# A change to a kernel

A Trainium2 kernel in raw Bass. Each change is traced through the code before it is run; then its result is given, and at the end why.

## The inputs

The reference program's inputs, by name, type and shape:

~~~text
x: float32 [6250, 64]
src: int32 [200000]
dst: int32 [200000]
edge_type_4: int32 [200000]
L1_gnn_lin_w: float32 [256, 64]
L1_gnn_attn_src: float32 [4, 64]
L1_gnn_attn_dst: float32 [4, 64]
L1_gnn_out_w: float32 [64, 256]
L1_gnn_out_b: float32 [64]
L1_gnn_ln_g: float32 [64]
L1_gnn_ln_b: float32 [64]
L2_gnn_W: float32 [64, 128]
L2_gnn_b: float32 [64]
L2_gnn_gamma: float32 [64]
L2_gnn_beta: float32 [64]
L3_gnn_r: float32 [4, 128, 64]
L3_gnn_a: float32 [4, 64]
L3_gnn_Wa_w: float32 [64, 128]
L3_gnn_Wa_b: float32 [64]
L3_gnn_lin_w: float32 [64, 128]
L3_gnn_lin_b: float32 [64]
~~~

## The kernel

This version passes the check below. Parts that the changes do not touch are left out, as marked.

~~~python
from contextlib import ExitStack
import numpy as np
import concourse.bass as bass
from concourse import mybir
F32 = mybir.dt.float32
BF16 = mybir.dt.bfloat16
F16 = mybir.dt.float16
I32 = mybir.dt.int32
U32 = mybir.dt.uint32
ALU = mybir.AluOpType
ACT = mybir.ActivationFunctionType
AX_X = mybir.AxisListType.X
P = 128
N = 6250
E = 200000
D = 64
H = 4
R = 4
WINDOWS = -(-N // P)
# ... lines 20 to 31 left out
WG = 7
NG = WINDOWS // WG
BANK = 512
AGG = D + 1
HA = H * D + H
# ... lines 37 to 50 left out
V_OUT_B, V_LN_G, V_LN_B, V_EDGE_B, V_GAMMA, V_BETA, V_A3, V_WA_B, V_LIN3_B = range(9)
# ... lines 52 to 56 left out
class Chain:
    def __init__(self, eng, sem, base=0):
        self.eng, self.sem, self.base, self.n = eng, sem, base, 0
    def __call__(self, ins):
        self.n += 1
        ins.then_inc(self.sem, 1)
        self.eng.wait_ge(self.sem, self.base + self.n)
# ... lines 64 to 79 left out
def build(nc, x_in, edges, order_src, weights, vectors, lin3, out):
    outer = ExitStack()
    with outer:
        def keep(name, shape, dt=F32):
            return outer.enter_context(nc.sbuf_tensor(name, shape, dt))
# ... lines 85 to 93 left out
        held = dram("held", (BATCHES * P, B * AGG), F32)
        score_flat = dram("score_flat", (KP, P), F32)
        weight_flat = dram("weight_flat", (KP, P), F32)
        X = keep("X", [P, WINDOWS * D])
# ... lines 98 to 100 left out
        ident = keep("ident", [P, P])
# ... lines 102 to 104 left out
        before = keep("before", [P, P], BF16)
# ... lines 106 to 117 left out
        PS = outer.enter_context(nc.psum_tensor("PS", [P, 8 * BANK], F32))
# ... lines 119 to 121 left out
        part1 = parts[:, 2 * WINDOWS * HA:2 * WINDOWS * HA + WINDOWS * 3 * H] \
            .rearrange("p (w c f) -> p w c f", c=3, f=H)
        X3 = X[:, :].rearrange("p (w d) -> p w d", d=D)
        sums_psum = PS[:, 0:NG * BANK].rearrange("p (k c) -> p k c", c=BANK)[:, :, 0:WG * AGG] \
            .rearrange("p k (j f) -> p k j f", f=AGG)
        def bank(b, n=1):
            return PS[:, b * BANK:(b + n) * BANK]
        def vec(i):
            return Vt[:, i * D:(i + 1) * D]
        def rows_of(t, w):
            return t.unsqueeze(1).to_broadcast([P, w, D])
# ... lines 133 to 135 left out
        def hold(eng, which, sem, value):
            eng.wait_ge(sem, value)
            eng.sem_inc(paces[which], 1)
# ... lines 139 to 146 left out
        class Phase:
# ... lines 148 to 154 left out
            def sb(self, name, shape, dt=F32):
                return self.ctx.enter_context(nc.sbuf_tensor(f"{self.name}_{name}", shape, dt))
            def sem(self, name):
                new = self.ctx.enter_context(nc.semaphore(f"{self.name}_{name}"))
                assert new.num not in spent
                spent.append(new.num)
                return new
# ... lines 162 to 185 left out
        def split3(link, src, hi, mid, low, rest):
            link(nc.vector.tensor_copy(hi, src))
            link(nc.vector.tensor_tensor(rest, src, hi, ALU.subtract))
            link(nc.vector.tensor_copy(mid, rest))
            link(nc.vector.tensor_tensor(rest, rest, mid, ALU.subtract))
            link(nc.vector.tensor_copy(low, rest))
        def gather_rows(pool, table, ring, idx_ready, ring_used, rows_in):
            def turn(t):
                for s in range(2):
                    b = t * 2 + s
                    ring_free(pool, ring_used, b)
                    hold(pool, "gpsimd", idx_ready, b + 1)
                    for u in range(B):
                        pool.indirect_dma_start(
                            out=ring(s, u), out_offset=None, in_=table,
                            in_offset=bass.IndirectOffsetOnAxis(ap=idx_now[:, s, u:u + 1], axis=0),
                        ).then_inc(rows_in[s], 16)
            over_turns(pool, turn)
        def load_keys(sp, flat, ring, b, s, ring_used, keys_in):
            ring_free(sp, ring_used, b)
            sp.dma_start(ring[:, s, :], flat.rearrange("k e -> (k e)").unsqueeze(0)
                         [:, bass.ds(b * BE, BE)].to_broadcast([P, BE])).then_inc(keys_in[s], 16)
        def part1_at(w, c):
            at = 2 * WINDOWS * HA
            return parts[:, bass.ds(w * (3 * H) + (at + c * H), H)]
        def part2_at(w, c):
            return parts[:, bass.ds(w * (3 * D) + c * D, D)]
        def put_indices(idx, b, s, idx_ready):
            nc.vector.tensor_copy(idx_now[:, s, :], idx[:, bass.ds(b * B, B)]).then_inc(idx_ready, 1)
        def one_hot_edges(OH, s, b, key=key):
            return nc.vector.tensor_tensor(
                OH[:, s], iotaF[:, :].unsqueeze(1).to_broadcast([P, B, P]),
                key[:, bass.ds(b * B, B)].unsqueeze(2).to_broadcast([P, B, P]), ALU.is_equal)
        def lower_parts(pool, T, MSG, hi_ready, rest_ready, mid_ready, msg_ready):
            def low(b, s):
                hold(pool, "gpsimd", mid_ready, b + 1)
                nc.gpsimd.tensor_tensor(MSG[:, s, 2], T[:, s], MSG[:, s, 1], ALU.subtract).then_inc(msg_ready, 1)
            def lower(b, s, n):
                hold(pool, "gpsimd", hi_ready, b + 1)
                nc.gpsimd.tensor_tensor(T[:, s], T[:, s], MSG[:, s, 0], ALU.subtract).then_inc(rest_ready, 1)
                if not (isinstance(b, int) and b == 0):
# ... lines 227 to 230 left out
        def load_places(eng, row, b, bound):
            name = str(eng.engine).split(".")[-1]
            if name not in place_regs:
                place_regs[name] = [eng.alloc_register(f"place_{name}_{u}") for u in range(B)]
            eng.load(place_regs[name], row[0:1, bass.ds(b * B, B)])
            return [eng.snap(r, min_val=0, max_val=bound) for r in place_regs[name]]
        A_MAX = (WINDOWS - 1) * AGG + (WINDOWS - 1) // WG * (BANK - WG * AGG)
# ... lines 238 to 243 stand in the diff
            with nc.Block() as block:
                @block.sync
                def _(sp):
                    sp.dma_start(X3, x_in.rearrange("(w p) d -> p w d", p=P)).then_inc(loaded, 16)
                    sp.dma_start(Wt[:, :], weights).then_inc(loaded, 16)
# ... lines 249 to 252 left out
                def _(pool):
# ... lines 254 to 259 left out
                    count(iotaT[:, :], [[P, R]], 1)
                @block.vector
                def _(dve):
                    nc.vector.memset(ones[:, :], 1.0)
                    dve.wait_ge(consts, 4)
                    nc.vector.tensor_scalar(ident[:, :], iotaF[:, :], iotaP[:, :], None, ALU.is_equal)
                    nc.vector.tensor_scalar(before[:, :], iotaF[:, :], iotaP[:, :], None, ALU.is_gt)
        with Phase("order") as ph:
# ... lines 268 to 287 left out
            def windows_of(s, b):
                return nc.vector.tensor_tensor(
                    OHW[:, s], iotaF[:, 0:OW].unsqueeze(1).to_broadcast([P, B, OW]),
                    win[:, bass.ds(b * B, B)].unsqueeze(2).to_broadcast([P, B, OW]), ALU.is_equal)
            with nc.Block() as block:
# ... lines 293 to 300 left out
                def _(pool):
                    to = by_src.rearrange("t (e f) -> (t e) f", f=2)
                    def turn(t):
                        for s in range(2):
                            b = t * 2 + s
                            hold(pool, "gpsimd", place_ready, b + 1)
                            for u in range(B):
                                pool.indirect_dma_start(
                                    out=to, out_offset=bass.IndirectOffsetOnAxis(ap=idx_now[:, s, u:u + 1], axis=0),
                                    in_=pay_now[:, s, u, :], in_offset=None).then_inc(scattered[s], 16)
                    turn(0)
                    with pool.Fori(1, O_TURNS) as t:
# ... lines 313 to 316 left out
                def _(pe):
                    pe.wait_ge(rawf_ready, 1)
                    for f in range(2):
                        for g in range(GROUPS):
                            at = f * 4 * BANK + g * P
                            ins = nc.tensor.transpose(PS[:, at:at + P], rawf[:, f, g, :], ident[:, :])
                    ins.then_inc(columns, 1)
                    def count(t):
                        for s in range(2):
                            w = t * 2 + s
                            hold(pe, "tensor", in_window, w + 1)
                            for g in range(GROUPS):
                                ins = nc.tensor.matmul(PS[:, bass.ds(w + 5 * BANK, 1)], IN[:, s, g * P:(g + 1) * P],
                                                       ones[:, 0:1], start=(g == 0), stop=(g == GROUPS - 1))
                            ins.then_inc(counted, 1)
                    with pe.Fori(0, OW // 2) as t:
# ... lines 333 to 346 left out
                    with pe.Fori(1, O_TURNS) as t:
                        rank(t)
                @block.vector
                def _(dve):
                    link = Chain(dve, seq)
# ... lines 352 to 355 left out
                    link(nc.vector.tensor_copy(pay[:, :, 0], PS[:, 0:KP]))
                    link(nc.vector.tensor_copy(pay[:, :, 1], PS[:, 4 * BANK:4 * BANK + KP]))
# ... lines 358 to 377 left out
                    def place(t):
                        for s in range(2):
# ... lines 380 to 395 left out
                            nc.vector.tensor_copy(pay_now[:, s], pay[:, bass.ds(b * B, B), :]).then_inc(place_ready, 1)
# ... lines 397 to 403 left out
        def pair_up_in(ph, table, fields_n, interleaved, key, gather_idx, w_row, key_to, typed):
# ... lines 405 to 417 left out
            with nc.Block() as block:
# ... lines 419 to 425 left out
                def _(pool):
# ... lines 427 to 431 left out
                    for g in range(GROUPS):
                        pool.indirect_dma_start(
                            out=rows_i[:, g, :], out_offset=None, in_=table,
                            in_offset=bass.IndirectOffsetOnAxis(ap=tcol[:, g:g + 1], axis=0)).then_inc(rows_in, 16)
# ... lines 436 to 486 left out
            columns, taken, stored = ph.sem("columns"), ph.sem("taken"), ph.sem("stored")
            with nc.Block() as block:
                @block.sync
                def _(sp):
                    sp.wait_ge(rows_done, 1 + typed)
                    sp.dma_start(key_to.rearrange("(g p) e -> p g e", p=P), key_b[:, :, :]).then_inc(stored, 16)
                    if typed:
                        sp.dma_start(code_flat.rearrange("(g p) e -> p g e", p=P), code_h[:, :, :]).then_inc(stored, 16)
                    sp.wait_ge(stored, 16 + 16 * typed)
                @block.vector
                def _(dve):
                    link = Chain(dve, seq2)
# ... lines 499 to 519 left out
                    nc.vector.tensor_scalar(gather_idx, PS[:, 0:KP], float(NP - 1), None, ALU.min).then_inc(taken, 1)
                    dve.wait_ge(columns, 2)
                    link(nc.vector.tensor_tensor(key, PS[:, 4 * BANK:4 * BANK + KP], key, ALU.subtract))
                    link(nc.vector.tensor_scalar(key, key, -1.0, float(P), ALU.max, ALU.min))
                    if typed:
# ... lines 525 to 527 left out
                        dve.wait_ge(taken, 1)
                        dve.wait_ge(columns, 3)
                        link(nc.vector.scalar_tensor_tensor(row_idx[:, :], PS[:, 0:KP], float(NP), gather_idx,
                                                            ALU.mult, ALU.add))
                @block.tensor
                def _(pe):
                    pe.wait_ge(fields_ready, 1)
                    for f in range(fields_n):
                        if f == 2:
                            pe.wait_ge(taken, 1)
                        for g in range(GROUPS):
                            at = (f % 2) * 4 * BANK + g * P
                            ins = nc.tensor.transpose(PS[:, at:at + P], fields[:, f, g, :], ident[:, :])
# ... lines 541 to 547 left out
        with Phase("mean") as ph:
# ... lines 549 to 553 left out
            with nc.Block() as block:
# ... lines 555 to 558 left out
                def _(dve):
                    put_indices(src_idx, 0, 0, idx_ready)
                    put_indices(src_idx, 1, 1, idx_ready)
                    nc.vector.memset(PS[:, 0:NG * BANK], 0.0).then_inc(zeroed, 1)
# ... lines 563 to 581 left out
                                ins = add_up(pe, OH, s, u, at[u], G[:, s, u, :], AGG)
                            ins.then_inc(agg_done, 1)
                    over_turns(pe, turn)
        with Phase("node1") as ph:
            Y = ph.sb("Y", [P, WINDOWS * D])
# ... lines 587 to 600 stand in the diff
                def _(act):
                    take_root(act, tools, 1)
                    with act.Fori(0, NG) as g:
                        act.wait_ge(turned, g + 1)
                        nc.scalar.copy(XT[:, :], PS[0:D, 0:WG * P]).then_inc(xt_ready, 1)
                @block.vector
                def _(dve):
                    link = Chain(dve, seq)
                    link(nc.vector.tensor_copy(deg[:, :].rearrange("p (k j) -> p k j", j=WG), sums_psum[:, :, :, D]))
                    link(nc.vector.tensor_scalar(deg[:, :], deg[:, :], 1.0, None, ALU.max))
                    link(nc.vector.reciprocal(inv[:, :], deg[:, :]))
                    for k in range(NG):
                        ins = nc.vector.tensor_tensor(
                            Y3[:, k * WG:(k + 1) * WG, :], sums_psum[:, k, :, 0:D],
                            inv[:, k * WG:(k + 1) * WG].unsqueeze(2).to_broadcast([P, WG, D]), ALU.mult)
                    link(ins)
                    link(nc.vector.tensor_tensor(Y[:, :], Y[:, :], X[:, :], ALU.add))
                    layer_norm(dve, link, Y[:, :], X[:, :], tools, 1)
# ... lines 619 to 635 stand in the diff
                        sp.wait_ge(tab_ready, g + 1)
                        sp.dma_start(att_table[bass.ds(g * (WG * P), WG * P), :].rearrange("(j p) f -> p j f", p=P),
                                     TAB[:, :, :]).then_inc(stored, 16)
                    sp.wait_ge(stored, 16 * NG)
                @block.tensor
                def _(pe):
                    for c in range(2 * H):
                        h = c % H
                        ins = nc.tensor.matmul(bank(7)[0:D, c:c + 1],
                                               Wt[:, W_LIN1 + h * D:W_LIN1 + (h + 1) * D],
# ... lines 646 to 661 stand in the diff
            KEYS = ph.sb("KEYS", [P, 2, BE], BF16)
            OHT = ph.sb("OHT", [P, 2, B, P], BF16)
            AL = ph.sb("AL", [P, 2, B, H])
            MSG = ph.sb("MSG", [P, 2, B, HA])
            keys_in = [ph.sem(f"keys_in{s}") for s in range(2)]
# ... lines 667 to 672 left out
            with nc.Block() as block:
# ... lines 674 to 695 left out
                def _(dve):
                    put_indices(by_src_idx, 0, 0, idx_ready)
                    put_indices(by_src_idx, 1, 1, idx_ready)
                    def take_sums(b, u, places):
                        dve.wait_ge(agg_done, b * B + u + 1)
                        if not (isinstance(b, int) and b * B + u == 0):
                            dve.wait_ge(added, b * B + u)
                        to = sums1[:, bass.ds(places[u] * HA, HA)]
                        nc.vector.tensor_tensor(to, to, bank(sums_bank[u])[:, 0:HA], ALU.add).then_inc(added, 1)
                    def one_hot_half(b, s, half):
                        us = slice(half * B // 2, (half + 1) * B // 2)
                        return nc.vector.tensor_tensor(
                            OH[:, s, us], iotaF[:, :].unsqueeze(1).to_broadcast([P, B // 2, P]),
                            by_src_key[:, bass.ds(b * B + half * (B // 2), B // 2)].unsqueeze(2)
# ... lines 710 to 722 left out
                    def turn(t):
                        for s in range(2):
                            b = t * 2 + s
                            first = isinstance(b, int) and b == 0
                            link = Chain(dve, seq, b)
# ... lines 728 to 759 left out
                def _(pe):
# ... lines 761 to 769 left out
                    def sum_heads(b, s):
                        pe.wait_ge(oh_ready, b + 1)
                        for u in range(B):
# ... lines 773 to 778 left out
                            elif not (isinstance(b, int) and b == 0):
# ... lines 780 to 789 left out
        with Phase("node2") as ph:
# ... lines 791 to 794 left out
            stage = ph.sb("stage", [P, WG, H, D])
# ... lines 796 to 798 left out
            staged, turned, xt_ready = ph.sem("staged"), ph.sem("turned"), ph.sem("xt_ready")
            made, gseq, neg_ready, exp_ready = ph.sem("made"), ph.sem("gseq"), ph.sem("neg_ready"), ph.sem("exp_ready")
            with nc.Block() as block:
                @block.scalar
                def _(act):
                    with act.Fori(0, NG) as g:
                        for h in range(H):
                            act.wait_ge(turned, g * H + (h + 1))
                            nc.scalar.copy(XT[:, h, :], PS[0:D, (h % 3) * 2 * BANK:(h % 3) * 2 * BANK + WG * P]) \
                                .then_inc(xt_ready, 1)
# ... lines 809 to 813 left out
                def _(dve):
                    link = Chain(dve, seq)
# ... lines 816 to 822 left out
                    with dve.Fori(0, NG) as g:
                        w = bass.ds(g * WG, WG)
                        nc.vector.tensor_tensor(
                            stage[:, :, :, :], s4[:, w, :].rearrange("p w (h d) -> p w h d", d=D),
                            inv[:, w, :].unsqueeze(3).to_broadcast([P, WG, H, D]), ALU.mult).then_inc(staged, 1)
                        dve.wait_ge(made, g + 1)
                        nc.vector.tensor_tensor(Y3[:, w, :], bank(6)[:, 0:WG * D].rearrange("p (j d) -> p j d", d=D),
                                                rows_of(vec(V_OUT_B), WG), ALU.add).then_inc(gseq, 1)
                    dve.wait_ge(gseq, NG)
# ... lines 832 to 836 left out
                    link(nc.vector.tensor_tensor(Y[:, :], Y[:, :], X[:, :], ALU.add))
                    layer_norm(dve, link, Y[:, :], Y[:, :], tools, 1)
                    link(nc.vector.tensor_tensor(Y3, Y3, rows_of(vec(V_LN_G), WINDOWS), ALU.mult))
                    link(nc.vector.tensor_tensor(Y3, Y3, rows_of(vec(V_LN_B), WINDOWS), ALU.add))
                    link(nc.vector.tensor_tensor(Y[:, :], Y[:, :], X[:, :], ALU.add))
                    layer_norm(dve, link, Y[:, :], X[:, :], tools, 2)
                @block.tensor
                def _(pe):
# ... lines 845 to 850 left out
                    with pe.Fori(0, NG) as g:
                        hold(pe, "tensor", staged, g + 1)
                        for h in range(H):
                            if h == 3:
                                hold(pe, "tensor", xt_ready, g * H + 1)
                            for j in range(WG):
                                at = (h % 3) * 2 * BANK + j * P
                                ins = nc.tensor.transpose(PS[0:D, at:at + P], stage[:, j, h, :], ident[:, :])
                            ins.then_inc(turned, 1)
                        pe.wait_ge(xt_ready, g * H + H)
                        for j in range(WG):
                            for h in range(H):
                                ins = nc.tensor.matmul(bank(6)[:, j * D:(j + 1) * D], XT[:, h, j * P:(j + 1) * P],
                                                       C1[:, h, :], start=(h == 0), stop=(h == H - 1))
# ... lines 865 to 876 stand in the diff
            with nc.Block() as block:
                @block.sync
                def _(sp):
                    with sp.Fori(0, NG) as g:
                        sp.wait_ge(tab_ready, g + 1)
                        sp.dma_start(edge_table[bass.ds(g * (WG * P), WG * P), :].rearrange("(j p) f -> p j f", p=P),
                                     TAB[:, :, :]).then_inc(stored, 16)
                    sp.wait_ge(stored, 16 * NG)
                @block.scalar
                def _(act):
                    with act.Fori(0, NG) as g:
                        act.wait_ge(turned, g + 1)
                        nc.scalar.copy(XT[:, :], PS[0:D, 0:WG * P]).then_inc(xt_ready, 1)
                @block.vector
                def _(dve):
# ... lines 892 to 920 stand in the diff
            OHT = ph.sb("OHT", [P, 2, B, P], BF16)
            HS = ph.sb("HS", [P, 2, B, D])
            SQ = ph.sb("SQ", [P, 2, B, D])
            mom = ph.sb("mom", [D, 4])
# ... lines 925 to 927 left out
            stored = [ph.sem(f"stored{s}") for s in range(2)]
# ... lines 929 to 932 left out
            with nc.Block() as block:
# ... lines 934 to 937 left out
                def _(sp):
                    def turn(t):
# ... lines 940 to 942 left out
                        for s in range(2):
                            b = t * 2 + s
                            sp.wait_ge(h_ready, b + 1)
                            sp.dma_start(held[bass.ds(b * P, P), 0:B * D],
                                         HS[:, s].rearrange("p b d -> p (b d)")).then_inc(stored[s], 16)
                    over_turns(sp, turn)
                    for s in range(2):
                        sp.wait_ge(stored[s], 16 * TURNS)
# ... lines 951 to 962 left out
                def _(dve):
# ... lines 964 to 966 left out
                    def turn(t):
                        for s in range(2):
# ... lines 969 to 976 left out
                            if not (isinstance(b, int) and b < 2):
                                dve.wait_ge(summed, b - 1)
                                dve.wait_ge(stored[s], 16 * t)
# ... lines 980 to 983 left out
                    link = Chain(dve, seq)
# ... lines 985 to 994 left out
                    link(nc.vector.tensor_tensor(scale, bank(5)[:, D:2 * D], vec(V_GAMMA), ALU.mult))
                    link(nc.vector.tensor_tensor(shift, bank(5)[:, 0:D], scale, ALU.mult))
                    link(nc.vector.tensor_tensor(shift, vec(V_BETA), shift, ALU.subtract))
                @block.tensor
                def _(pe):
                    pe.wait_ge(zeroed, 1)
                    def turn(t):
                        for s in range(2):
# ... lines 1003 to 1011 left out
                            if not (isinstance(b, int) and b == 0):
                                sum_moments(b - 1, 1 - s)
                    def sum_moments(b, s):
                        pe.wait_ge(sq_ready, b + 1)
                        for u in range(B):
                            one = valid[:, bass.ds(b * B + u, 1)]
# ... lines 1018 to 1024 left out
                    for c in range(2):
                        ins = nc.tensor.matmul(bank(5)[:, c * D:(c + 1) * D], momb[:, c, :], ident[0:D, 0:D],
                                               start=True, stop=True)
                    ins.then_inc(spread, 1)
        with Phase("edge_b") as ph:
# ... lines 1030 to 1038 left out
            with nc.Block() as block:
                @block.sync
                def _(sp):
                    def load(b, s, n):
                        ring_free4(sp, mult, b)
                        sp.dma_start(HS[:, s].rearrange("p b d -> p (b d)"),
                                     held[bass.ds(b * P, P), 0:B * D]).then_inc(held_in[s], 16)
# ... lines 1046 to 1050 left out
                def _(act):
                    def mid(b, s):
                        act.wait_ge(rest_ready, b + 1)
                        nc.scalar.copy(MSG[:, s, 1], T[:, s]).then_inc(mid_ready, 1)
                    def part(b, s, n):
# ... lines 1056 to 1059 left out
                        if not (isinstance(b, int) and b == 0):
# ... lines 1061 to 1064 left out
                def _(dve):
                    nc.vector.memset(PS[:, 0:NG * BANK], 0.0).then_inc(zeroed, 1)
                    def norm(b, s, n):
                        dve.wait_ge(held_in[s], 16 * (n + 1))
                        ring_free4(dve, hi_ready, b)
                        nc.vector.tensor_tensor(NORMED[:, s], HS[:, s], rows_of(stat[:, 0:D], B),
# ... lines 1071 to 1074 left out
                        nc.vector.tensor_tensor(NORMED[:, s], NORMED[:, s], rows_of(stat[:, D:2 * D], B),
# ... lines 1076 to 1089 left out
        with Phase("node3") as ph:
# ... lines 1091 to 1095 left out
            with nc.Block() as block:
# ... lines 1097 to 1100 left out
                def _(dve):
                    link = Chain(dve, seq)
                    link(nc.vector.reciprocal(inv[:, :], deg[:, :]))
                    for k in range(NG):
                        ins = nc.vector.tensor_tensor(
                            Y3[:, k * WG:(k + 1) * WG, :], sums_psum[:, k, :, 0:D],
                            inv[:, k * WG:(k + 1) * WG].unsqueeze(2).to_broadcast([P, WG, D]), ALU.mult)
                    link(ins)
# ... lines 1109 to 1120 stand in the diff
            with nc.Block() as block:
                @block.sync
                def _(sp):
                    with sp.Fori(0, NG) as g:
                        sp.wait_ge(tab_ready, g * 4 + 4)
                        for r in range(R):
                            sp.dma_start(gate_table[bass.ds(g * (WG * P) + r * NP, WG * P), :]
                                         .rearrange("(j p) f -> p j f", p=P), TAB[:, :, r, :]).then_inc(stored, 16)
# ... lines 1129 to 1163 stand in the diff
                                                   Wt[:, W_DST3:W_DST3 + Q3], start=True, stop=True)
                        ins.then_inc(p_made, 1)
                        pe.wait_ge(p_taken, g + 1)
                        for j in range(WG):
# ... lines 1168 to 1173 stand in the diff
            OHT = ph.sb("OHT", [P, 2, R, BE], BF16)
            Z = ph.sb("Z", [P, 2, B, 2 * D])
            L = ph.sb("L", [P, 2, B, D])
            HS = ph.sb("HS", [P, 2, B, AGG])
            keys_in = [ph.sem(f"keys_in{s}") for s in range(2)]
            rows_in = [ph.sem(f"rows_in{s}") for s in range(2)]
            stored = [ph.sem(f"stored{s}") for s in range(2)]
# ... lines 1181 to 1183 left out
            with nc.Block() as block:
# ... lines 1185 to 1188 left out
                def _(sp):
                    for s in range(2):
                        load_keys(sp, code_flat, CODES, s, s, oht_ready, keys_in)
                    def turn(t):
                        for s in range(2):
# ... lines 1194 to 1196 left out
                            sp.dma_start(held[bass.ds(b * P, P), :],
                                         HS[:, s].rearrange("p b d -> p (b d)")).then_inc(stored[s], 16)
                    over_turns(sp, turn)
                    for s in range(2):
                        sp.wait_ge(stored[s], 16 * TURNS)
# ... lines 1202 to 1212 left out
                def _(dve):
# ... lines 1214 to 1217 left out
                    def one_hot_nodes(s):
                        for r in range(R):
# ... lines 1220 to 1224 left out
                    def turn(t):
                        for s in range(2):
                            b = t * 2 + s
                            link = Chain(dve, seq, b * 3)
                            if not (isinstance(b, int) and b == 0):
# ... lines 1230 to 1240 left out
                            link(nc.vector.tensor_tensor(L[:, s], L[:, s], rows_of(vec(V_A3), B), ALU.mult))
                            link(nc.vector.reduce_sum(score[:, bass.ds(b * B, B)], L[:, s], AX_X))
                            dve.wait_ge(gate_ready, b + 1)
                            if not (isinstance(b, int) and b < 2):
                                dve.wait_ge(stored[s], 16 * t)
# ... lines 1246 to 1249 left out
                def _(pe):
                    def turn(t):
                        for s in range(2):
# ... lines 1253 to 1256 left out
                            for u in range(B):
                                to = bank(2 * s + u // 4)[:, u % 4 * 2 * D:(u % 4 + 1) * 2 * D]
                                for c in range(3):
                                    mine = parts[:, bass.ds(at[u] * (3 * Q3) + c * Q3, Q3)] \
                                        .rearrange("p (k d) -> p k d", d=D)
                                    for r in range(R):
                                        ins = nc.tensor.matmul(
                                            to.rearrange("p (k d) -> p k d", d=D), OHT[:, s, r, u * P:(u + 1) * P],
                                            mine[:, 0:r + 2:r + 1, :], start=(c == 0 and r == 0),
                                            stop=(c == 2 and r == R - 1))
                            ins.then_inc(dst_done, 1)
                    over_turns(pe, turn)
        with Phase("softmax") as ph:
# ... lines 1270 to 1278 left out
            seq, turned, sr_ready, stored = ph.sem("seq"), ph.sem("turned"), ph.sem("sr_ready"), ph.sem("stored")
# ... lines 1280 to 1282 left out
            with nc.Block() as block:
                @block.sync
                def _(sp):
                    sp.dma_start(K16[:, :], key_flat.rearrange("(p j) e -> p (j e)", p=P)).then_inc(loaded, 16)
                    sp.wait_ge(sr_ready, 1)
                    sp.dma_start(score_flat.rearrange("(g p) e -> p g e", p=P), SR[:, :, :]).then_inc(stored, 16)
                    sp.wait_ge(stored, 16)
# ... lines 1290 to 1296 left out
                def _(act):
                    act.wait_ge(turned, 1)
                    nc.scalar.copy(SR[:, :, :].rearrange("p g e -> p (g e)"), PS[:, 0:KP]).then_inc(sr_ready, 1)
# ... lines 1300 to 1304 left out
                def _(pe):
                    for g in range(GROUPS):
                        ins = nc.tensor.transpose(PS[:, g * P:(g + 1) * P], score[:, g * P:(g + 1) * P], ident[:, :])
                    ins.then_inc(turned, 1)
# ... lines 1309 to 1369 left out
        with Phase("gate_b") as ph:
# ... lines 1371 to 1378 left out
            with nc.Block() as block:
                @block.sync
                def _(sp):
                    def load(b, s, n):
                        ring_free4(sp, weighed, b)
                        sp.dma_start(HS[:, s].rearrange("p b d -> p (b d)"),
                                     held[bass.ds(b * P, P), :]).then_inc(held_in[s], 16)
# ... lines 1386 to 1390 left out
                def _(act):
                    def mid(b, s):
                        act.wait_ge(rest_ready, b + 1)
                        nc.scalar.copy(MSG[:, s, 1], T[:, s]).then_inc(mid_ready, 1)
                    def part(b, s, n):
                        act.wait_ge(weighed, b + 1)
                        ring_free4(act, agg_done, b)
                        nc.scalar.copy(MSG[:, s, 0], T[:, s]).then_inc(hi_ready, 1)
# ... lines 1399 to 1403 left out
                def _(dve):
                    nc.vector.memset(PS[:, 0:NG * BANK], 0.0).then_inc(zeroed, 1)
# ... lines 1406 to 1427 left out
        with Phase("node4") as ph:
# ... lines 1429 to 1432 left out
            stage = ph.sb("stage", [P, WG, 2 * D])
            XT = ph.sb("XT", [P, WG * P])
            tools = norm_tools(ph)
            seq, staged, turned, xt_ready = ph.sem("seq"), ph.sem("staged"), ph.sem("turned"), ph.sem("xt_ready")
            made, gseq, x_ready, stored = ph.sem("made"), ph.sem("gseq"), ph.sem("x_ready"), ph.sem("stored")
            with nc.Block() as block:
                @block.sync
                def _(sp):
                    sp.wait_ge(x_ready, 1)
                    full = N // P
                    sp.dma_start(out[0:full * P, :].rearrange("(w p) d -> p w d", p=P),
                                 Y3[:, 0:full, :]).then_inc(stored, 16)
                    sp.dma_start(out[full * P:N, :], Y3[0:N - full * P, full, :]).then_inc(stored, 16)
                    sp.wait_ge(stored, 32)
                @block.scalar
                def _(act):
                    with act.Fori(0, NG) as g:
                        act.wait_ge(turned, g + 1)
                        nc.scalar.copy(XT[:, :], PS[:, 0:WG * P]).then_inc(xt_ready, 1)
                    take_root(act, tools, 1)
                @block.vector
                def _(dve):
# ... lines 1455 to 1463 left out
                    with dve.Fori(0, NG) as g:
                        w = bass.ds(g * WG, WG)
                        nc.vector.tensor_copy(stage[:, :, :], cat[:, w, :]).then_inc(staged, 1)
                        dve.wait_ge(made, g + 1)
                        nc.vector.tensor_tensor(Y3[:, w, :], bank(2)[:, 0:WG * D].rearrange("p (j d) -> p j d", d=D),
                                                rows_of(vec(V_LIN3_B), WG), ALU.add).then_inc(gseq, 1)
                    dve.wait_ge(gseq, NG)
# ... lines 1471 to 1473 left out
                    nc.vector.tensor_copy(X[:, 0:1], Y[:, 0:1]).then_inc(x_ready, 1)
                @block.tensor
                def _(pe):
                    with pe.Fori(0, NG) as g:
# ... lines 1478 to 1480 left out
                        ins.then_inc(turned, 1)
                        pe.wait_ge(xt_ready, g + 1)
# ... lines 1483 to 1485 left out
                        ins.then_inc(made, 1)
# ... lines 1487 to 1518 left out
~~~

## The check

Each version is built for the chip and then run in the instruction-level simulator with its race detector on. The run must end, and the outputs must be finite and agree with the reference within bounds. A version can fail by a data race, a semaphore race, a deadlock, NaN or inf, wrong values, a read of memory that it has not written, or a refusal by the build. The simulator fills memory that was never written with NaN and refuses most reads of bytes that still belong to an earlier tile.

## Change 1, to the kernel above

~~~diff
--- before.py
+++ after.py
@@ -238,6 +238,11 @@
         def add_up(pe, OH, s, u, a, rows, width):
             return nc.tensor.matmul(PS[:, bass.ds(a, width)], OH[:, s, u, :], rows, start=False,
                                     stop=True, skip_group_check=True)
+        def turn_x(g):
+            for j in range(WG):
+                ins = nc.tensor.transpose(PS[0:D, j * P:(j + 1) * P],
+                                          X[:, bass.ds(g * (WG * D) + j * D, D)], ident[:, :])
+            return ins
         with Phase("start") as ph:
             iotaP = ph.sb("iotaP", [P, 1])
             loaded, consts = ph.sem("loaded"), ph.sem("consts")
@@ -587,14 +592,13 @@
             Y3 = Y[:, :].rearrange("p (w d) -> p w d", d=D)
             inv = ph.sb("inv", [P, WINDOWS])
             WA = ph.sb("WA", [D, 2 * H])
-            stage = ph.sb("stage", [P, WG, D])
             XT = ph.sb("XT", [D, WG * P])
             TAB = ph.sb("TAB", [P, WG, D + H])
             rest = ph.sb("rest", [P, WG, H])
-            full = ph.sb("full", [P, WG, H])
+            a_dst = ph.sb("a_dst", [P, WG, H])
             tools = norm_tools(ph)
             seq, wa_done, wa_ready = ph.sem("seq"), ph.sem("wa_done"), ph.sem("wa_ready")
-            staged, turned, xt_ready, made = ph.sem("staged"), ph.sem("turned"), ph.sem("xt_ready"), ph.sem("made")
+            turned, xt_ready, made, taken = ph.sem("turned"), ph.sem("xt_ready"), ph.sem("made"), ph.sem("taken")
             gseq, tab_ready, stored = ph.sem("gseq"), ph.sem("tab_ready"), ph.sem("stored")
             with nc.Block() as block:
                 @block.scalar
@@ -619,17 +623,22 @@
                     nc.vector.memset(sums1[:, :], 0.0)
                     dve.wait_ge(wa_done, 1)
                     nc.vector.tensor_copy(WA[:, :], bank(7)[0:D, 0:2 * H]).then_inc(wa_ready, 1)
-                    with dve.Fori(0, NG) as g:
+                    def group(g):
                         gl = Chain(dve, gseq, g * 5)
-                        nc.vector.tensor_copy(stage[:, :, :], X3[:, bass.ds(g * WG, WG), :]).then_inc(staged, 1)
+                        w = bass.ds(g * WG, WG)
+                        if not isinstance(g, int):
+                            dve.wait_ge(stored, g * 16)
+                        nc.vector.tensor_copy(TAB[:, :, 0:D], X3[:, w, :])
                         dve.wait_ge(made, g + 1)
                         m3 = bank(2)[:, 0:WG * 2 * H].rearrange("p (j f) -> p j f", f=2 * H)
-                        nc.vector.tensor_copy(TAB[:, :, 0:D], stage[:, :, :])
                         nc.vector.tensor_copy(TAB[:, :, D:D + H], m3[:, :, 0:H]).then_inc(tab_ready, 1)
-                        w = bass.ds(g * WG, WG)
-                        split3(gl, m3[:, :, H:2 * H], part1[:, w, 0, :], part1[:, w, 1, :], part1[:, w, 2, :],
+                        nc.vector.tensor_copy(a_dst[:, :, :], m3[:, :, H:2 * H]).then_inc(taken, 1)
+                        dve.wait_ge(taken, g + 1)
+                        split3(gl, a_dst[:, :, :], part1[:, w, 0, :], part1[:, w, 1, :], part1[:, w, 2, :],
                                rest[:, :, :])
-                        dve.wait_ge(stored, g * 16 + 16)
+                    group(0)
+                    with dve.Fori(1, NG) as g:
+                        group(g)
                 @block.sync
                 def _(sp):
                     with sp.Fori(0, NG) as g:
@@ -646,16 +655,18 @@
                                                Wt[:, W_ATT + c:W_ATT + c + 1], start=True, stop=True)
                     ins.then_inc(wa_done, 1)
                     pe.wait_ge(wa_ready, 1)
-                    with pe.Fori(0, NG) as g:
-                        hold(pe, "tensor", staged, g + 1)
-                        for j in range(WG):
-                            ins = nc.tensor.transpose(PS[0:D, j * P:(j + 1) * P], stage[:, j, :], ident[:, :])
-                        ins.then_inc(turned, 1)
+                    def group(g):
+                        turn_x(g).then_inc(turned, 1)
                         pe.wait_ge(xt_ready, g + 1)
+                        if not isinstance(g, int):
+                            pe.wait_ge(taken, g)
                         for j in range(WG):
                             ins = nc.tensor.matmul(bank(2)[:, j * 2 * H:(j + 1) * 2 * H], XT[:, j * P:(j + 1) * P],
                                                    WA[:, :], start=True, stop=True)
                         ins.then_inc(made, 1)
+                    group(0)
+                    with pe.Fori(1, NG) as g:
+                        group(g)
         with Phase("attention") as ph:
             G = ph.sb("G", [P, 2, B, D + H])
             OH = ph.sb("OH", [P, 2, B, P])
@@ -865,12 +876,11 @@
                         ins.then_inc(made, 1)
         with Phase("tables2") as ph:
             WE = ph.sb("WE", [D, 2 * D])
-            stage = ph.sb("stage", [P, WG, D])
             XT = ph.sb("XT", [D, WG * P])
             TAB = ph.sb("TAB", [P, WG, D])
             full = ph.sb("full", [P, WG, D])
             rest = ph.sb("rest", [P, WG, D])
-            we_ready, staged, turned = ph.sem("we_ready"), ph.sem("staged"), ph.sem("turned")
+            we_ready, turned, taken = ph.sem("we_ready"), ph.sem("turned"), ph.sem("taken")
             xt_ready, made, gseq = ph.sem("xt_ready"), ph.sem("made"), ph.sem("gseq")
             tab_ready, stored = ph.sem("tab_ready"), ph.sem("stored")
             pq = PS[:, 2 * BANK:2 * BANK + WG * 2 * D].rearrange("p (j f) -> p j f", f=2 * D)
@@ -892,29 +902,36 @@
                     nc.vector.tensor_tensor(WE[:, 0:D], Wt[:, W_EDGE_I:W_EDGE_I + D], Wt[:, W_EDGE_J:W_EDGE_J + D],
                                             ALU.subtract).then_inc(we_ready, 1)
                     nc.vector.tensor_copy(WE[:, D:2 * D], Wt[:, W_EDGE_J:W_EDGE_J + D]).then_inc(we_ready, 1)
-                    with dve.Fori(0, NG) as g:
-                        gl = Chain(dve, gseq, g * 6)
+                    def group(g):
+                        gl = Chain(dve, gseq, g * 5)
                         w = bass.ds(g * WG, WG)
-                        nc.vector.tensor_copy(stage[:, :, :], X3[:, w, :]).then_inc(staged, 1)
                         dve.wait_ge(made, g + 1)
+                        if not isinstance(g, int):
+                            dve.wait_ge(stored, g * 16)
                         nc.vector.tensor_copy(TAB[:, :, :], pq[:, :, D:2 * D]).then_inc(tab_ready, 1)
-                        gl(nc.vector.tensor_tensor(full[:, :, :], pq[:, :, 0:D], rows_of(vec(V_EDGE_B), WG), ALU.add))
+                        nc.vector.tensor_tensor(full[:, :, :], pq[:, :, 0:D], rows_of(vec(V_EDGE_B), WG),
+                                                ALU.add).then_inc(taken, 1)
+                        dve.wait_ge(taken, g + 1)
                         split3(gl, full[:, :, :], part2[:, w, 0, :], part2[:, w, 1, :], part2[:, w, 2, :],
                                rest[:, :, :])
-                        dve.wait_ge(stored, g * 16 + 16)
+                    group(0)
+                    with dve.Fori(1, NG) as g:
+                        group(g)
                 @block.tensor
                 def _(pe):
                     pe.wait_ge(we_ready, 2)
-                    with pe.Fori(0, NG) as g:
-                        hold(pe, "tensor", staged, g + 1)
-                        for j in range(WG):
-                            ins = nc.tensor.transpose(PS[0:D, j * P:(j + 1) * P], stage[:, j, :], ident[:, :])
-                        ins.then_inc(turned, 1)
+                    def group(g):
+                        turn_x(g).then_inc(turned, 1)
                         pe.wait_ge(xt_ready, g + 1)
+                        if not isinstance(g, int):
+                            pe.wait_ge(taken, g)
                         for j in range(WG):
                             ins = nc.tensor.matmul(pq[:, j, :], XT[:, j * P:(j + 1) * P], WE[:, :],
                                                    start=True, stop=True)
                         ins.then_inc(made, 1)
+                    group(0)
+                    with pe.Fori(1, NG) as g:
+                        group(g)
         with Phase("edge_a") as ph:
             G = ph.sb("G", [P, 2, B, D])
             KEYS = ph.sb("KEYS", [P, 2, BE], BF16)
@@ -1109,12 +1126,11 @@
                     link(nc.vector.tensor_tensor(Y[:, :], Y[:, :], X[:, :], ALU.add))
                     layer_norm(dve, link, Y[:, :], X[:, :], tools, 1)
         with Phase("tables3") as ph:
-            stage = ph.sb("stage", [P, WG, D])
             XT = ph.sb("XT", [D, WG * P])
             TAB = ph.sb("TAB", [P, WG, R, T3])
             full = ph.sb("full", [P, WG, Q3])
             rest = ph.sb("rest", [P, WG, Q3])
-            staged, turned, xt_ready, p_made = ph.sem("staged"), ph.sem("turned"), ph.sem("xt_ready"), ph.sem("p_made")
+            turned, xt_ready, p_made = ph.sem("turned"), ph.sem("xt_ready"), ph.sem("p_made")
             p_taken, q_made, tab_ready, stored = ph.sem("p_taken"), ph.sem("q_made"), ph.sem("tab_ready"), ph.sem("stored")
             gseq = ph.sem("gseq")
             wide = PS[:, BANK:8 * BANK].rearrange("p (j c) -> p j c", c=BANK)[:, :, 0:Q3]
@@ -1129,35 +1145,38 @@
                     sp.wait_ge(stored, 16 * R * NG)
                 @block.scalar
                 def _(act):
-                    with act.Fori(0, NG) as g:
+                    def group(g):
                         act.wait_ge(turned, g + 1)
                         nc.scalar.copy(XT[:, :], PS[0:D, 0:WG * P]).then_inc(xt_ready, 1)
+                        if not isinstance(g, int):
+                            act.wait_ge(stored, g * (16 * R))
+                        for r in range(R):
+                            nc.scalar.copy(TAB[:, :, r, 0:D], X3[:, bass.ds(g * WG, WG), :])
                         act.wait_ge(q_made, g + 1)
                         for r in range(R):
-                            nc.scalar.copy(TAB[:, :, r, 0:D], stage[:, :, :])
                             nc.scalar.copy(TAB[:, :, r, D:2 * D], wide[:, :, 0:D])
                             nc.scalar.copy(TAB[:, :, r, 2 * D:T3], wide[:, :, (r + 1) * D:(r + 2) * D]) \
                                 .then_inc(tab_ready, 1)
+                    group(0)
+                    with act.Fori(1, NG) as g:
+                        group(g)
                 @block.vector
                 def _(dve):
                     with dve.Fori(0, NG) as g:
-                        gl = Chain(dve, gseq, g * 6)
+                        gl = Chain(dve, gseq, g * 5)
                         w = bass.ds(g * WG, WG)
-                        nc.vector.tensor_copy(stage[:, :, :], X3[:, w, :]).then_inc(staged, 1)
                         dve.wait_ge(p_made, g + 1)
-                        gl(nc.vector.tensor_tensor(full[:, :, 0:D], wide[:, :, 0:D], rows_of(vec(V_WA_B), WG), ALU.add))
+                        nc.vector.tensor_tensor(full[:, :, 0:D], wide[:, :, 0:D], rows_of(vec(V_WA_B), WG), ALU.add)
                         nc.vector.tensor_copy(full[:, :, D:Q3], wide[:, :, D:Q3]).then_inc(p_taken, 1)
                         dve.wait_ge(p_taken, g + 1)
                         split3(gl, full[:, :, :], part3[:, w, 0, :], part3[:, w, 1, :], part3[:, w, 2, :],
                                rest[:, :, :])
-                        dve.wait_ge(stored, g * (16 * R) + 16 * R)
                 @block.tensor
                 def _(pe):
-                    with pe.Fori(0, NG) as g:
-                        hold(pe, "tensor", staged, g + 1)
-                        for j in range(WG):
-                            ins = nc.tensor.transpose(PS[0:D, j * P:(j + 1) * P], stage[:, j, :], ident[:, :])
-                        ins.then_inc(turned, 1)
+                    def group(g):
+                        if not isinstance(g, int):
+                            hold(pe, "tensor", tab_ready, g * R)
+                        turn_x(g).then_inc(turned, 1)
                         pe.wait_ge(xt_ready, g + 1)
                         for j in range(WG):
                             ins = nc.tensor.matmul(wide[:, j, :], XT[:, j * P:(j + 1) * P],
@@ -1168,6 +1187,9 @@
                             ins = nc.tensor.matmul(wide[:, j, :], XT[:, j * P:(j + 1) * P],
                                                    Wt[:, W_SRC3:W_SRC3 + Q3], start=True, stop=True)
                         ins.then_inc(q_made, 1)
+                    group(0)
+                    with pe.Fori(1, NG) as g:
+                        group(g)
         with Phase("gate_a") as ph:
             G = ph.sb("G", [P, 2, B, T3])
             CODES = ph.sb("CODES", [P, 2, BE], F16)
~~~

### Trace

1. Hunks in order.
   - Helper `turn_x(g)`: seven transposes of X columns into `PS[0:D, 0:896]` (banks 0 and 1), returning the last.
   - node1 buffers: `stage` and `full` go, `a_dst` comes; semaphore `staged` goes, `taken` comes.
   - node1 DVE: group 0 is peeled; `stored` is waited before the TAB write, no longer at the end of the trip.
   - node1 PE: `hold` on `staged` goes; `taken >= g` guards bank 2.
   - tables2: the same shape, pq in banks 2 and 3, Chain base `g * 5`.
   - tables3: `stage` and `staged` go; ACT fills TAB from X3 and waits on `stored`; PE holds on `tab_ready >= g * R`; Chain base `g * 5`.

2. `turn_x` legality. The input is `[P, 64]` of fp32 SBUF, the output is 64 partitions by 128 columns. With j = 3 columns 384 to 511 end bank 0; j = 4 begins bank 1, so no output straddles. The largest column is 6*448 + 6*64 + 64 = 3136 = 49*64, the width of X. For g = 0 the offset is static. A register-held offset on PE already occurs in `mine`, as a matmul operand. Whether the builder refuses one on a transpose input has no printed line against it; a small risk remains.

3. Who writes X before PE reads it in node1? `layer_norm(..., X[:, :], tools, 1)` is on DVE in the same Block, and the old order ran through `staged`. DVE then does the memset, waits `wa_done`, and copies WA with `.then_inc(wa_ready, 1)`. PE keeps `pe.wait_ge(wa_ready, 1)` before group(0). DVE is a strict FIFO, so that increment follows the last write of X, and also the DVE reads of `sums_psum` in banks 0 to 6. Closed by the `wa_ready` wait.

4. X and PSUM at the start of tables2 and tables3. tables2 still waits `we_ready`, 2. In tables3 PE now starts with `turn_x(0)` and no wait, after node3's DVE wrote X and read banks 0 to 6. Does the Block boundary order engines? In softmax, PE begins with transposes of `score`, which gate_a's DVE wrote, with no wait in front. That printed line only works if the phase boundary is a barrier, so tables3's first read rests on the same boundary.

5. node1, banks 0 and 1 and XT. Trip 0: transposes, turned = 1; ACT copies, xt_ready = 1; PE waits 1, runs matmuls, made = 1. Trip 1: `turn_x(1)` overwrites banks 0 and 1; PE has already waited xt_ready 1, so ACT's read is done. ACT writes XT again after turned = 2. Can the trip 0 matmuls still be reading XT? The Trainium skill's TensorE page says matmuls start and complete in program order, so the last transpose of trip 1 completes after them. The same holds at g = 6, with turned = 7. The LDWEIGHTS pull-ahead only moves a load earlier, which cannot lengthen a read of XT, and the trip's loads of XT stand behind the `xt_ready` wait.

6. node1, bank 2. DVE reads m3 twice: the TAB copy, then the `a_dst` copy with `taken`. PE at g = 1 waits taken 1, at g = 3 waits 3, at g = 6 waits 6. The TAB copy precedes the `a_dst` copy on a FIFO engine, so `taken` covers both. split3 then reads only `a_dst`, after `dve.wait_ge(taken, g + 1)`. PE writing banks 0 and 1 while DVE reads bank 2 is a different bank, so no collision.

7. node1, TAB and `stored`. DVE trip 1 waits 16, trip 3 waits 48, trip 6 waits 96 before the first TAB write. SP issues DMA g only after tab_ready g + 1, and trip g + 1 reaches its increment only after stored 16(g + 1). So one DMA is in flight and no partial count of two can meet a wait. The 0:D copy carries no increment but precedes the one that does; DVE order covers it. SP's final wait of 112 ends the last DMA.

8. Chains. split3 makes five links, base `g * 5`: trip 1 starts at 5 and ends at 10. Correct in node1. In tables2 and tables3 the sixth link, on `full`, was removed and the base changed from 6 to 5, so it agrees. `a_dst`, `full` and `rest` are reused only after the last link of the earlier trip was waited.

9. tables2. DVE waits `made`, then stored 16g, copies TAB (tab_ready), computes `full` (taken), waits taken, splits. Both pq reads come before `taken`. PE waits taken g before the matmuls into banks 2 and 3. j = 3 covers columns 384 to 511 of bank 2, inside one bank. DVE's RAW on `full` is closed by its own wait on `taken`.

10. tables3, overlap of the transposes with `wide`. `wide` begins at bank 1 and the transposes use bank 1 columns 512 to 895. Can `turn_x(1)` hit ACT's reads of q? PE holds `tab_ready >= 4`; ACT increments once per r on the last read, R = 4, so all q reads of trip 0 are done. Trip 3 needs 12, trip 6 needs 24. DVE's p reads end before `p_taken`, which PE waited before q. Closed by the hold.

11. tables3, other data. DVE's add into `full[:, :, 0:D]` has no increment now; the following copy increments `p_taken`, waited before split3. FIFO completion covers the add; node1's `link(ins)` after its seven-instruction loop leans on the same order. ACT waits stored 64g before writing TAB; SP issued exactly 4g DMAs by then, so only full completion meets it. ACT's early X3 copies touch SBUF only, so they collide with no PE write. XT is rewritten after turned g + 1, past q of trip g - 1.

12. Deadlock. node1: PE trip 1 needs taken 1, which needs made 1 only. DVE trip 1 needs stored 16, which needs tab_ready 1. tables3: PE trip 1 needs tab_ready 4, which needs q_made 1 and p_taken 1, both from trip 0; ACT trip 1 needs turned 2, then stored 64, which SP supplies after tab_ready 4. No cycle.

13. Dropped names and `hold`. No printed line of these phases uses `stage` or `staged` afterwards. `hold` also increments `paces`; no printed line reads that count, so nothing is concluded from it. Semaphore totals do not grow and SBUF shrinks.

14. The values moved are the same X data, so the numbers should not change. The riskiest new access is tables3's `turn_x(g)` into bank 1 under ACT's q reads, closed by `hold(pe, "tensor", tab_ready, g * R)`. No fault was found; the forecast is a pass, with residual doubt on `paces` and the dynamic transpose operand.

Verdict before the run: it passes the check (chance of passing: 87 in 100).

### Result

The version was refused by the build.

~~~text
AssertionError: a register-held lhsT / LDWEIGHTS address is not supported with float32 operands
  line 649, in build: @block.tensor
  line 669, in _: group(g)
  line 659, in group: turn_x(g).then_inc(turned, 1)
  line 243, in turn_x: ins = nc.tensor.transpose(PS[0:D, j * P:(j + 1) * P],
~~~

## Trying a fix

The message refuses a register-held address for a float32 `lhsT`. Line 243 is the transpose in `turn_x`; line 669 is `group(g)` under node1's `with pe.Fori(1, NG) as g:`, so `group(0)` was already built. The data operand of a transpose is the stationary one, and `X` is float32; `g * (WG * D) + j * D` holds the loop register. Step 2 raised the risk, but its precedent `mine` is the moving operand. Replacing the static `stage` slice with `X[:, bass.ds(...)]` set it off. tables2 and tables3 make the same call in a PE loop. A repair must give `turn_x` an integer `g` in all three. Unrolling PE's trips does so without restoring `stage`. The `isinstance` guards must then become `if g:`, or every trip would skip its wait.

~~~diff
--- before.py
+++ after.py
@@ -659,5 +659,5 @@
                         turn_x(g).then_inc(turned, 1)
                         pe.wait_ge(xt_ready, g + 1)
-                        if not isinstance(g, int):
+                        if g:
                             pe.wait_ge(taken, g)
                         for j in range(WG):
@@ -665,6 +665,5 @@
                                                    WA[:, :], start=True, stop=True)
                         ins.then_inc(made, 1)
-                    group(0)
-                    with pe.Fori(1, NG) as g:
+                    for g in range(NG):
                         group(g)
         with Phase("attention") as ph:
@@ -924,5 +923,5 @@
                         turn_x(g).then_inc(turned, 1)
                         pe.wait_ge(xt_ready, g + 1)
-                        if not isinstance(g, int):
+                        if g:
                             pe.wait_ge(taken, g)
                         for j in range(WG):
@@ -930,6 +929,5 @@
                                                    start=True, stop=True)
                         ins.then_inc(made, 1)
-                    group(0)
-                    with pe.Fori(1, NG) as g:
+                    for g in range(NG):
                         group(g)
         with Phase("edge_a") as ph:
@@ -1175,5 +1173,5 @@
                 def _(pe):
                     def group(g):
-                        if not isinstance(g, int):
+                        if g:
                             hold(pe, "tensor", tab_ready, g * R)
                         turn_x(g).then_inc(turned, 1)
@@ -1188,6 +1186,5 @@
                                                    Wt[:, W_SRC3:W_SRC3 + Q3], start=True, stop=True)
                         ins.then_inc(q_made, 1)
-                    group(0)
-                    with pe.Fori(1, NG) as g:
+                    for g in range(NG):
                         group(g)
         with Phase("gate_a") as ph:
~~~

All seven trips now form the same kind of static X slice that `group(0)` already built, so the refusal should go in all three phases. Waits and increments keep their values: `taken` from 1 to 6, `tab_ready` from 4 to 24. PE's program grows by six copies of each body. The remaining risk is a fault that the early refusal hid, such as one around `paces` or the phase boundary before tables3's first transpose; a pass is likelier. Chance of passing: 83 in 100.

The patched version passed the check.

The pass confirms that integer offsets cure the refusal for the check and that the check finds no second fault; the patched version was not run on a chip. That tables2 and tables3 needed the mend was not tested alone. Only PE's three loops are given up. "must give `turn_x` an integer `g`" is too strong: a static staging buffer also serves. "six copies" is false: two bodies become seven, five more.

## Why change 1 failed

The build's own message supplies the rule: a float32 stationary operand may not have its address in a register. That a transpose's data is stationary follows from `in.T @ identity` beside `lhsT.T @ rhs`, on the TensorE page of the Trainium skill. Before the change, the register offset sat on DVE's copy into `stage`, and PE read `stage[:, j, :]` at a fixed address.

On a chip. The build refuses this version, so no program exists and nothing reaches a chip.

The trace in hindsight. Step 2 went wrong. It reached the deciding operand, then set it aside because "A register-held offset on PE already occurs in `mine`, as a matmul operand", and called the rest "a small risk". Step 14 placed the greatest risk in tables3's bank 1, which the hold does guard, and kept "the dynamic transpose operand" only as residual doubt.

The stationary operand beside `mine` is `OHT[:, s, r, u * P:(u + 1) * P]`, declared BF16 and indexed by Python integers. The step also leaned on no printed line forbidding the new form.

The printed code offered at most a hint, not the rule. `add_up` keeps its register offset `bass.ds(a, width)` on the output while `OH[:, s, u, :]` is static. Setting stationary and moving operands apart would have made the new X operand the main risk. The passing run of the patched version bears out the buffer and semaphore steps 5 to 11 in the order of their waits, which the patch left as it was.

To carry over. When a change makes TensorE read an operand at a register-held offset, as dropping a staging copy can, check which operand that is: a transpose's input is the stationary one, and the build refuses a register-held stationary address with float32 operands.
